# A change to a kernel

A Trainium2 kernel in raw Bass. Each change is traced through the code before it is run; then its result is given, and at the end why.

## The inputs

From the reference program:

~~~python
kernel_name = 'mk_gnn_ffn_d1_gnn_r32_0107b0'
~~~

The reference program's inputs, by name, type and shape:

~~~text
x: float32 [625, 256]
src: int32 [20000]
dst: int32 [20000]
L0_gnn_W0: float32 [512, 256]
L0_gnn_b0: float32 [256]
L0_gnn_W1: float32 [512, 256]
L0_gnn_b1: float32 [256]
L0_gnn_W2: float32 [512, 256]
L0_gnn_b2: float32 [256]
L0_gnn_Wf: float32 [1024, 256]
L0_gnn_bf: float32 [256]
L0_ffn_Wg: float32 [256, 8]
L0_ffn_bg: float32 [8]
L0_ffn_W1: float32 [8, 256, 512]
L0_ffn_b1: float32 [8, 512]
L0_ffn_W2: float32 [8, 512, 256]
L0_ffn_b2: float32 [8, 256]
~~~

## The kernel

This version passes the check below. Parts that the changes do not touch are left out, as marked.

~~~python
import concourse.bass as bass
from concourse import mybir
from contextlib import ExitStack
import numpy as np
NODES = 625
EDGES = 20000
D = 256
LEVELS = 3
EXPERTS = 8
HID = 512
EPS = 1e-5
P = 128
NT = -(-NODES // P)
NPAD = NT * P
LAST = NODES - (NT - 1) * P
KC = D // P
HC = HID // P
EP = 125
ET = EDGES // EP
EH = 2
EQ = ET // EH
assert EP * ET == EDGES and EQ * EH == ET and EQ <= P
CT = 4
UNITS = ET // CT
UNROLL = 8
RING = 4
TURNS = UNITS // UNROLL
PANES = 4
TURN_W = (9, 10, 13, 17, 19)
CHUNKS = UNROLL + 2 * (UNITS - UNROLL)
KSLOT = NT * max(TURN_W) * CT
SPLIT = 3 * P
SPLIT_CHUNK = UNROLL + 2 * (UNITS - 2 * UNROLL)
def chunks_of(u):
    if u < UNROLL:
        return [(u, 0, CT)]
    k = UNROLL + 2 * (u - UNROLL)
    return [(k, 0, CT // 2), (k + 1, CT // 2, CT // 2)]
def chunks_before(u):
    return chunks_of(u)[0][0] if u < UNITS else CHUNKS
def turn_of_chunk(k):
    return 0 if k < UNROLL else 1 + (k - UNROLL) // (2 * UNROLL)
WD = 36
GRING = 2
AW = NPAD + WD
MAX_PASSES = -(-NODES // WD)
LOW = 32
KEY = 1024
assert 2 * CT * EP < 4096
assert GRING * NT * WD * CT <= RING * KSLOT
WARM_GATE, WARM_ROUTE, WARM_GATHER = 6, 22, 14
ROUND = float(2 ** 30)
NOT_PICKED = 4096.0
MAX_TILES = (2 * NODES + EXPERTS * (P - 1)) // P
MAX_PAIRS = MAX_TILES // 2
SLOT_TILES = 2 * (MAX_PAIRS + 2)
SPARE = NODES
FIXED = -(-2 * NODES // P)
AHEAD = 5
assert FIXED % 4 == 2 and SPARE + P <= NPAD + P
def build(nc, x, src, dst, W, B, Wf, bf, Wg, bg, W1, b1, W2, b2, out):
    f32, f32r = mybir.dt.float32, mybir.dt.float32r
    bf16, i32, i16, u32 = mybir.dt.bfloat16, mybir.dt.int32, mybir.dt.int16, mybir.dt.uint32
    ALU = mybir.AluOpType
    ACT = mybir.ActivationFunctionType
    AX = mybir.AxisListType
    ds = bass.ds
    ctx = ExitStack()
    with ctx:
        def sb(name, shape, dt, scope=ctx):
            return scope.enter_context(nc.sbuf_tensor(name, shape, dt))
        def sem(name):
            return ctx.enter_context(nc.semaphore(name))
# ... lines 74 to 91 left out
        x2_rows = nc.dram_tensor("x2_rows", (NPAD + P, D), f32, kind="Internal").ap()
# ... lines 93 to 143 left out
        ffn = ExitStack()
# ... lines 145 to 163 left out
        slot_1 = sb("slot_1", [P, 2, NT], f32, ffn)
        slot_i = sb("slot_i", [P, 2, NT], i32, ffn)
        tile_pos_i = sb("tile_pos_i", [P, 2, 2, NT], i32, ffn)
        tile_pos = sb("tile_pos", [P, 2, 2, NT], bf16, ffn)
        place_0 = sb("place_0", [P, NT], f32, ffn)
        place_1 = sb("place_1", [P, NT], f32, ffn)
        from_1 = sb("from_1", [P, 2, NT], f32, ffn)
        in_1 = sb("in_1", [P, 2, NT], f32, ffn)
        in_tile = sb("in_tile", [P, 2, SLOT_TILES, NT], bf16, ffn)
        tile_start = sb("tile_start", [1, SLOT_TILES], f32, ffn)
        tile_no = sb("tile_no", [P, SLOT_TILES], bf16, ffn)
        row_part = sb("row_part", [P, 2, NT], bf16, ffn)
        iota_pos = sb("iota_pos", [P, P, 2 * NT], bf16, ffn)
        hot_place = sb("hot_place", [P, P, 2 * NT], bf16, ffn)
        row_in_tile = sb("row_in_tile", [P, 2, 2, SLOT_TILES, NT], bf16, ffn)
        spare_row = sb("spare_row", [P, 1], f32, ffn)
        unused = sb("unused", [P, SLOT_TILES], f32, ffn)
        row_high = sb("row_high", [P, SLOT_TILES], f32, ffn)
        row_1 = sb("row_1", [P, SLOT_TILES], f32, ffn)
        row_of = sb("row_of", [P, SLOT_TILES], i32, ffn)
        past = sb("past", [1, SLOT_TILES, EXPERTS], f32, ffn)
        owner = sb("owner", [1, SLOT_TILES + 1], f32, ffn)
        owner_i = sb("owner_i", [1, SLOT_TILES + 1], i32, ffn)
        pairs_i = sb("pairs_i", [1, 2], i32, ffn)
        iota_p = sb("iota_p", [P, P], f32, ffn)
        hot_slot = sb("hot_slot", [P, 2, NT, P], f32, ffn)
        x2_f = sb("x2_f", [P, NT, D], f32, ffn)
        xg = sb("xg", [P, FIXED + 2, D], f32, ffn)
        row_put = sb("row_put", [P, 2], i32, ffn)
        row_get = sb("row_get", [P, 2], i32, ffn)
        xt = sb("xt", [P, KC, 2 * P], f32, ffn)
        h_pre = sb("h_pre", [P, 2, HID], f32, ffn)
        h_act = sb("h_act", [P, 2, HID], f32, ffn)
        h_t = sb("h_t", [P, HC, P], f32, ffn)
        warm = sb("warm", [P, NT], f32, ffn)
        y_sb = sb("y_sb", [P, 4, D], f32, ffn)
        ffn.close()
        bank = [ctx.enter_context(nc.psum_tensor(f"bank{i}", [P, 512], f32)) for i in range(2)]
        cnt_ps = ctx.enter_context(nc.psum_tensor("cnt_ps", [P, 1024], f32))
        bank += [cnt_ps[:, 0:512], cnt_ps[:, 512:1024]]
        bank += [ctx.enter_context(nc.psum_tensor("bank4", [P, 512], f32))]
        g_ps = [ctx.enter_context(nc.psum_tensor(f"g_ps{i}", [P, 512], f32)) for i in range(3)]
        def g_tile(t):
            return g_ps[t // 2][:, (t % 2) * D:(t % 2) * D + D]
# ... lines 208 to 284 left out
        xc_t_ready = sem("xc_t_ready")
        score_ps = sem("score_ps")
        both_ready = sem("both_ready")
        prefix_ps = sem("prefix_ps")
        hot_ready = sem("hot_ready")
        gathered = sem("gathered")
        x2_f_done = sem("x2_f_done")
        x2_stored = sem("x2_stored")
        get_taken = sem("get_taken")
        put_taken = sem("put_taken")
        x_got = [sem(f"x_got{b}") for b in range(FIXED + 2)]
        x_t_done = sem("x_t_done")
        scattered = sem("scattered")
        xt_ready = sem("xt_ready")
        up_done = sem("up_done")
        pre_ready = sem("pre_ready")
        act_ready = sem("act_ready")
        t_done = sem("t_done")
        h_t_ready = sem("h_t_ready")
        down_done = sem("down_done")
        y_ready = sem("y_ready")
        experts_ready = sem("experts_ready")
        row_pairs_ready = sem("row_pairs_ready")
        row_ps = sem("row_ps")
        rows_ready = sem("rows_ready")
        pool_turn = sem("pool_turn")
        x1_stored = sem("x1_stored")
        all_scattered = sem("all_scattered")
        block = ctx.enter_context(nc.Block())
        x_rows = x[0:(NT - 1) * P, :].rearrange("(t p) d -> p t d", p=P)
        HALVES = [(0, 3 * P), (3 * P, NPAD)]
        Z_OUT = [(h, c) for h in range(2) for c in range(KC)]
        def part(i):
            (h, c) = Z_OUT[i]
            return slice(*HALVES[h]), c
        def xn_bank(i):
            (a, b) = HALVES[Z_OUT[i][0]]
            return (bank[2], bank[3], bank[4], g_ps[0])[i][:, 0:b - a]
        def z_bank(i):
            return bank[i][:, 0:HALVES[Z_OUT[i][0]][1] - HALVES[Z_OUT[i][0]][0]]
        def own0_bank(i):
            (a, b) = HALVES[Z_OUT[i][0]]
            return (g_ps[0], bank[4])[i % 2][:, 0:b - a]
        def ys_bank(l, t):
            return bank[(4, 2, 3, 2, 3)[t] if l == 0 else (4, 2, 3)[t % 3]][:, 0:D]
        COLS = [slice(0, SPLIT), slice(SPLIT, NPAD)]
        def gather_ps(h):
            return (bank[0], g_ps[1])[h][:, 0:D].rearrange("p (k s) -> p k s", k=KC)
        def pairs(eng):
            return eng.value_load(pairs_i[0:1, 0:1], min_val=1, max_val=MAX_PAIRS - FIXED // 2)
        def odd_tile(eng):
            return eng.value_load(pairs_i[0:1, 1:2], min_val=0, max_val=1)
        def experts_of(kind, a, b):
            _, ids = nc.values_load_multi_w_load_instructions(
                owner_i[0:1, a:b], engines=(kind,), min_val=0, max_val=EXPERTS - 1,
                skip_runtime_bounds_check_because="a count of at most EXPERTS, cut to EXPERTS - 1 just above")
            return ids
        def xc_bank(t):
            return (bank[0], bank[1], g_ps[0], g_ps[1], bank[0])[t][:, 0:D]
        def up_bank(s):
            return (bank[1], g_ps[0])[s % 2]
        def expert_of(eng, s):
            return eng.value_load(owner_i[0:1, ds(s, 1)], min_val=0, max_val=EXPERTS - 1)
        def pane(k):
            return (bank[0], bank[1], g_ps[1], g_ps[2])[k % PANES][:, 0:NT * TURN_W[turn_of_chunk(k)]]
        def hot_keys(u, n=1):
            w, r = TURN_W[u // UNROLL], u % RING
            slots = hot_key[:].rearrange("p (r f) -> p r f", r=RING)
            return slots[:, r:r + n, 0:NT * w * CT].rearrange("p r (w i) -> p r w i", i=CT)
        def turn_keys(g):
            o = NT * sum(TURN_W[:g]) * CT
            return key_tables[:, o:o + NT * TURN_W[g] * CT].rearrange("p (n w i) -> p n w i", n=NT, i=CT)
        iota_key = key_tables[:, 0:NT * WD * CT].rearrange("p (f i) -> p f i", i=CT)
        gen_span = diag[:, 0:2, 0:UNITS]
        gen_width, gen_base_i = over[:, 0:UNITS], base_i[:, 0:UNITS]
        needed, widest, passes = flags[:, 0:MAX_PASSES], flags[:, CHUNKS:CHUNKS + 1], meta[:]
        def gen_keys():
            return hot_key[:, 0:GRING * NT * WD * CT].rearrange("p (r w i) -> p r w i", r=GRING, i=CT)
        def gen_pane(c):
            return bank[c % 2][:, 0:NT * WD].rearrange("p (n w) -> p n w", n=NT)
        def pass_count(eng):
            return eng.value_load(passes_i[0:1, 0:1], min_val=1, max_val=MAX_PASSES)
        def general(eng):
            return eng.value_load(meta_i[0:1, 0:1], min_val=0, max_val=1)
        def gen_start(eng, c):
            return eng.value_load(gen_base_i[0:1, ds(c, 1)], min_val=0, max_val=NPAD)
        def edge_cols(a):
            return bank[3 + a][0:EP, 0:ET].rearrange("p (j q) -> p q j", j=EH)
        def span_cols(a):
            return (bank[2], g_ps[0])[a][:, 0:EQ]
        @block.sync
        def _(sp):
            def load_weights(l):
                if l < LEVELS:
                    sp.dma_start(w_stage[:, 0:2, :, :],
                                 W[l].rearrange("(h k p) d -> p h k d", h=2, k=KC)).then_inc(w_in[l], 16)
                sp.dma_start(w_stage[:, 2, :, :],
                             Wf[l * D:(l + 1) * D, :].rearrange("(k p) d -> p k d", k=KC)).then_inc(w_in[l], 16)
            sp.dma_start(dst_nat[:], dst.rearrange("(q j e) -> q j e", j=EH, e=EP)).then_inc(dst_in, 16)
            sp.dma_start(src_nat[:], src.rearrange("(q j e) -> q j e", j=EH, e=EP)).then_inc(src_in, 16)
            sp.wait_ge(x_zeroed, 1)
            sp.dma_start(x_sb[:, 0:NT - 1, :], x_rows).then_inc(x_in, 16)
            sp.dma_start(x_sb[0:LAST, NT - 1, :], x[(NT - 1) * P:NODES, :]).then_inc(x_in, 16)
            load_weights(0)
            sp.wait_ge(b_zeroed, 1)
            for i, b in enumerate(B + [bf]):
                for row in (i, LOW + i):
                    sp.dma_start(b_rows[row:row + 1, :], b.unsqueeze(0)).then_inc(small_in, 16)
            sp.dma_start(b0_col[:], B[0].rearrange("(k p) -> p k", k=KC), allow_slow_non_contiguous=True)\
                .then_inc(b0_in, 16)
            sp.dma_start(wg_sb[:], Wg.rearrange("(k p) e -> p k e", k=KC)).then_inc(ffn_w_in, 16)
            sp.dma_start(bg_bc[:], bg.partition_broadcast(P)).then_inc(ffn_w_in, 16)
            for e in range(EXPERTS):
                sp.dma_start(w1_sb[:, e, :, :], W1[e].rearrange("(k p) h -> p k h", k=KC)).then_inc(ffn_w_in, 16)
                sp.dma_start(w2_sb[:, e, :, :], W2[e].rearrange("(k p) d -> p k d", k=HC)).then_inc(ffn_w_in, 16)
            for l in range(1, LEVELS + 1):
                sp.wait_ge(w_split, l)
                load_weights(l)
                if l == 2:
                    sp.wait_ge(g_added, 1)
                    sp.wait_ge(ut_ready, 4)
                    sp.wait_ge(consts, 9)
                    for e in range(EXPERTS):
                        sp.dma_start(b1_bc[:, e, :], b1[e].partition_broadcast(P)).then_inc(b1_in, 16)
                    sp.dma_start(b2_bc[:], b2.rearrange("e d -> (e d)").partition_broadcast(P)
                                 .rearrange("p (e d) -> p e d", e=EXPERTS)).then_inc(b2_in, 16)
            sp.wait_ge(x1_ready, NT)
            sp.dma_start(out[0:(NT - 1) * P, :].rearrange("(t p) d -> p t d", p=P), x1_sb[:, 0:NT - 1, :])\
                .then_inc(x1_stored, 16)
            sp.dma_start(out[(NT - 1) * P:NODES, :], x1_sb[0:LAST, NT - 1, :]).then_inc(x1_stored, 16)
            sp.dma_start(out[SPARE:, :], x1_sb[:, 0, :]).then_inc(x1_stored, 16)
            sp.wait_ge(x2_f_done, NT)
            sp.dma_start(x2_rows[0:NPAD, :].rearrange("(t p) d -> p t d", p=P), x2_f[:]).then_inc(x2_stored, 16)
            sp.dma_start(x2_rows[NPAD:, :], x2_f[:, 0, :]).then_inc(x2_stored, 16)
            sp.wait_ge(experts_ready, 2)
            more = pairs(sp)
            is_odd = odd_tile(sp)
            for h in range(2):
                sp.wait_ge(x_got[h], more * 16 + 16)
            sp.wait_ge(scattered, more * 32 + is_odd * 16 + FIXED * 16)
            sp.sem_inc(all_scattered, 1)
        @block.gpsimd
        def _(pool):
            n = [0]
            def chain(ins):
                n[0] += 1
                ins.then_inc(pool_chain, 1)
                pool.wait_ge(pool_chain, n[0])
            pool.memset(x_sb[:, NT - 1, :], 0.0).then_inc(x_zeroed, 1)
            chain(pool.memset(ident[:], 0.0))
            pool.affine_select(out=ident[:], in_=ident[:], compare_op=ALU.not_equal, fill=1.0, base=0,
                               pattern=[[-1, P]], channel_multiplier=1).then_inc(consts, 1)
            pool.iota(count_lo[:], pattern=[[1, P]], base=0, channel_multiplier=0,
                      allow_small_or_imprecise_dtypes=True).then_inc(consts, 1)
            pool.iota(count_key[:], pattern=[[KEY, NT], [1, max(TURN_W)]], base=0, channel_multiplier=0,
                      allow_small_or_imprecise_dtypes=True).then_inc(consts, 1)
            pool.memset(ones_sq[:].bitcast(f32), 1.0).then_inc(consts, 1)
# ... lines 442 to 447 left out
            pool.memset(ones_bf[:], 1.0).then_inc(consts, 1)
            pool.iota(steps[:], pattern=[[WD, MAX_PASSES]], base=0, channel_multiplier=0,
                      allow_small_or_imprecise_dtypes=True).then_inc(consts, 1)
            pool.memset(a_f[:], 0.0).then_inc(a_zeroed, 1)
            chain(pool.memset(tri_bf[:], 0.0))
            pool.affine_select(out=tri_bf[:], in_=tri_bf[:], compare_op=ALU.is_ge, fill=1.0, base=0,
                               pattern=[[-1, P]], channel_multiplier=1).then_inc(consts, 1)
            pool.wait_ge(consts, 1)
            chain(pool.tensor_tensor(row_mask[:], ident[:, 0:LEVELS + 1], ident[:, LOW:LOW + LEVELS + 1], ALU.add))
# ... lines 457 to 463 left out
            chain(pool.tensor_tensor(shift[:], mv[:, :, 0], rstd[:], ALU.mult))
            pool.tensor_scalar(shift[:], shift[:], -1.0, None, ALU.mult).then_inc(rstd_ready, 1)
            pool.wait_ge(small_in, 16 * 2 * (LEVELS + 1))
            chain(pool.tensor_copy(b_split[:], b_rows[:]))
# ... lines 468 to 470 left out
            for l in range(1, LEVELS):
                pool.tensor_tensor(b_level[:, l - 1, :], b_split[:].bitcast(f32),
                                   row_mask[:, l:l + 1].broadcast_to((P, D)), ALU.mult).then_inc(b_ready, 1)
            def split_weights(l):
                r = l % 2
# ... lines 476 to 492 left out
                pool.wait_ge(pool_chain, n[0])
                pool.sem_inc(w_split, 1)
            pool.wait_ge(span_read, 2)
            pool.wait_ge(max_read, 2)
# ... lines 497 to 501 left out
            pool.tensor_scalar(flags[:, 2 * CHUNKS - 2:], lo[:, SPLIT_CHUNK:SPLIT_CHUNK + 2], -1.0,
                               float(SPLIT - 1), ALU.mult, ALU.add).then_inc(flagged, 1)
            pool.wait_ge(a_added, 2 * NT)
            pool.iota(iota_key.rearrange("p (n w) i -> p n w i", n=NT),
                      pattern=[[KEY, NT], [1, WD], [0, CT]], base=0, channel_multiplier=0,
                      allow_small_or_imprecise_dtypes=True).then_inc(consts, 1)
            split_weights(1)
            for l in range(2, LEVELS + 1):
                split_weights(l)
            pool.wait_ge(x1_ready, NT)
            small = dict(allow_small_or_imprecise_dtypes=True)
            pool.iota(iota_e[:], pattern=[[0, NT], [1, EXPERTS]], base=0, channel_multiplier=0, **small)\
                .then_inc(ffn_consts, 1)
            pool.memset(round_off[:], -ROUND).then_inc(ffn_consts, 1)
            pool.memset(slot_end[:], 0.0).then_inc(ffn_consts, 1)
            pool.wait_ge(ffn_consts, 3)
            pool.affine_select(out=iota_e[:], in_=iota_e[:], compare_op=ALU.is_ge, fill=-1.0, base=NODES - 1,
                               pattern=[[-P, NT], [0, EXPERTS]], channel_multiplier=-1).then_inc(ffn_consts, 1)
            pool.iota(iota_p[:], pattern=[[1, P]], base=1, channel_multiplier=0, **small).then_inc(ffn_consts, 1)
            pool.iota(tile_start[:], pattern=[[P, SLOT_TILES]], base=0, channel_multiplier=0, **small)\
                .then_inc(ffn_consts, 1)
            pool.iota(tile_no[:], pattern=[[1, SLOT_TILES]], base=1, channel_multiplier=0, **small).then_inc(ffn_consts, 1)
            pool.iota(row_part[:, 0, :], pattern=[[1, NT]], base=0, channel_multiplier=0, **small).then_inc(ffn_consts, 1)
            pool.iota(row_part[:, 1, :], pattern=[[0, NT]], base=1, channel_multiplier=1, **small).then_inc(ffn_consts, 1)
            pool.iota(spare_row[:], pattern=[[0, 1]], base=SPARE + 1, channel_multiplier=1, **small).then_inc(ffn_consts, 1)
            pool.iota(iota_pos[:], pattern=[[1, P], [0, 2 * NT]], base=0, channel_multiplier=0, **small)\
                .then_inc(ffn_consts, 1)
            pool.wait_ge(rows_ready, 1)
            pool.wait_ge(x2_stored, 32)
            def gather(b, rows):
                pool.indirect_dma_start(
                    out=xg[:, b, :], out_offset=None, in_=x2_rows,
                    in_offset=bass.IndirectOffsetOnAxis(ap=rows, axis=0)).then_inc(x_got[b], 16)
            def scatter(b, rows):
                pool.indirect_dma_start(
                    out=out, out_offset=bass.IndirectOffsetOnAxis(ap=rows, axis=0),
                    in_=y_sb[:, b, :], in_offset=None, compute_op=ALU.add).then_inc(scattered, 16)
            for s in range(2, AHEAD):
                gather(s, row_of[:, s:s + 1])
            pool.wait_ge(x1_stored, 48)
            for s in range(FIXED):
                if s:
                    pool.wait_ge(scattered, s * 16)
                pool.wait_ge(y_ready, s + 1)
                scatter(s % 4, row_of[:, s:s + 1])
                if AHEAD + s < FIXED + 4:
                    gather((AHEAD + s) % (FIXED + 2), row_of[:, AHEAD + s:AHEAD + s + 1])
            more = pairs(pool)
            is_odd = odd_tile(pool)
            def next_put(s, h):
                pool.tensor_copy(row_put[:, h:h + 1], row_of[:, ds(s, 1)]).then_inc(put_taken, 1)
            def late_scatter(s, h, n_late):
                pool.wait_ge(put_taken, n_late)
                pool.wait_ge(y_ready, s + 1)
                pool.wait_ge(scattered, s * 16)
                pool.sem_inc(pool_turn, 1)
                scatter(2 + h, row_put[:, h:h + 1])
            pool.tensor_copy(row_put[:, 0:1], row_of[:, FIXED:FIXED + 1]).then_inc(put_taken, 1)
            with pool.Fori(0, more) as p:
                for h in range(2):
                    s = p * 2 + (FIXED + h)
                    late_scatter(s, h, p * 2 + (h + 1))
                    next_put(s + 1, 1 - h)
                    pool.wait_ge(x_t_done, s + 1)
                    pool.tensor_copy(row_get[:, h:h + 1], row_of[:, ds(s + 4, 1)]).then_inc(get_taken, 1)
                    pool.wait_ge(get_taken, p * 2 + (h + 1))
                    pool.sem_inc(pool_turn, 1)
                    gather(h, row_get[:, h:h + 1])
            with pool.If(is_odd > 0):
                late_scatter(more * 2 + FIXED, 0, more * 2 + 1)
        @block.scalar
        def _(act):
            act.wait_ge(consts, 1)
            act.activation(std[:], ident[:, 0:NT], ACT.Sqrt)
            act.activation(a_hi[:, 2:, :], ident[:, 0:1].unsqueeze(2).broadcast_to((P, NT - 2, AW)), ACT.Copy,
                           scale=0.0).then_inc(a_zeroed, 1)
            def key_table(g):
                w = TURN_W[g]
                act.copy(turn_keys(g), count_key[:, :, 0:w].unsqueeze(3).broadcast_to((P, NT, w, CT)))\
                    .then_inc(tables, 1)
            act.wait_ge(consts, 2)
            act.copy(iota_lo[:], count_lo[:].unsqueeze(2).broadcast_to((P, P, CT))).then_inc(tables, 1)
# ... lines 584 to 592 left out
            def chunk_starts(a):
                _, starts = nc.values_load_multi_w_load_instructions(
                    base_i[0:1, a:a + 8], engines=(mybir.EngineType.Activation,), min_val=0, max_val=NODES - 1,
                    skip_runtime_bounds_check_because="the least of a chunk's node numbers, which are below NODES")
                return starts
            def write_pair(g, a, starts):
                for k in (a, a + 1):
                    act.wait_ge(pane_done, k + 1)
                    if k >= 2:
                        act.wait_ge(a_written, k - 1)
                    act.copy((a_hi, a_f)[k % 2][:, :, ds(starts[k - a], TURN_W[g])],
                             pane(k).rearrange("p (n w) -> p n w", n=NT)).then_inc(a_written, 1)
            def write_chunks(g, a, b):
                for a in range(a, b, 8):
                    starts = chunk_starts(a)
                    for k in range(a, a + 8, 2):
                        write_pair(g, k, starts[k - a:k - a + 2])
# ... lines 610 to 615 left out
            def xn_row(t):
                act.activation(xn[:, t, :], x_sb[:, t, :], ACT.Identity, bias=shift[:, t:t + 1], scale=rstd[:, t:t + 1])\
                    .then_inc(xn_ready, 1)
            def w_upper(i):
                act.copy(w_hi[:, 0, :, i * D:(i + 1) * D], w_stage[:, (1, 0, 2)[i], :, :]).then_inc(w_hi_done, 1)
            def ht_upper(i):
                (h, c) = Z_OUT[i]
                act.wait_ge(xn_t_done, i + 1)
                a, b = HALVES[h]
                act.copy(ht_hi[:, c, a:b], xn_bank(i)).then_inc(ht_hi_done, 1)
            def own0_out(i):
                cols, c = part(i)
                act.wait_ge(own0_ps, i + 1)
                act.activation(z0[:, c, cols], own0_bank(i), ACT.Identity, bias=b0_col[:, c:c + 1])\
                    .then_inc(own0_ready, 1)
            def ys_upper(l, t):
                act.wait_ge(ys_done, l * NT + t + 1)
                if l == 0:
                    act.copy(ys_hi[:, t, :], ys_bank(l, t)).then_inc(ys_hi_done, 1)
                else:
                    act.activation(ys_hi[:, t, :], ys_bank(l, t), ACT.Copy, scale=rdeg_col[:, t:t + 1])\
                        .then_inc(ys_hi_done, 1)
# ... lines 638 to 656 left out
            def write_units(g, u):
                starts = chunk_starts(chunks_before(u))
                for j in range(2):
                    write_pair(g, chunks_before(u) + 2 * j, starts[2 * j:2 * j + 2])
                return starts[4:]
            def write_rest(g, u, starts):
                for j in range(2):
                    write_pair(g, chunks_before(u) + 2 * j, starts[2 * j:2 * j + 2])
# ... lines 665 to 681 left out
            own0_out(3)
            def gen_write_turn(turn, g):
                for c in range(UNROLL):
                    start = gen_start(act, g * UNROLL + c)
                    act.wait_ge(gen_written, turn * UNROLL + (c + 2))
                    act.wait_ge(gen_done, turn * UNROLL + (c + 1))
                    act.copy(a_f[:, :, ds(start, WD)], gen_pane(c)).then_inc(gen_written, 1)
            act.wait_ge(meta_ready, 1)
            with act.If(general(act) > 0):
# ... lines 691 to 725 left out
            def x_transposed(s, h):
                act.wait_ge(x_t_done, s - 1)
                act.copy(xt[:, :, h * P:(h + 1) * P], bank[0][:, 0:D].rearrange("p (k s) -> p k s", k=KC))\
                    .then_inc(xt_ready, 1)
            def gelu(s, h):
                act.wait_ge(pre_ready, s + 1)
                act.activation(h_act[:, h, :], h_pre[:, h, :], ACT.Gelu).then_inc(act_ready, 1)
            def h_transposed(s):
                act.wait_ge(t_done, s + 1)
                act.copy(h_t[:], bank[2].rearrange("p (k s) -> p k s", k=HC)).then_inc(h_t_ready, 1)
            def x_gathered(h):
                act.wait_ge(gathered, h + 1)
                act.copy(xt[:, :, h * P:(h + 1) * P], gather_ps(h)).then_inc(xt_ready, 1)
# ... lines 739 to 759 left out
        def _(dve):
            n = [0]
            def mark(ins):
                n[0] += 1
                ins.then_inc(vec, 1)
            def wait_marked():
                dve.wait_ge(vec, n[0])
            def chain(ins):
                mark(ins)
                wait_marked()
# ... lines 770 to 780 left out
            def read_span(a, op, done):
                dve.tensor_reduce(span_bc[:, a, 0:UNROLL], span_cols(a)[:, 0:2 * UNROLL].rearrange("p (c h) -> p c h", h=2),
                                  AX.X, op).then_inc(done, 1)
                dve.tensor_copy(span_bc[:, a, UNROLL:], span_cols(a)[:, 2 * UNROLL:]).then_inc(done, 1)
            def relative_keys(t0, c0, c1):
                n_i = CT if c0 == 0 else CT // 2
                q0, q1 = t0 // EH, (t0 + (c1 - c0) * n_i) // EH
                rel = edge_rel[:, 1, t0:t0 + (c1 - c0) * n_i].rearrange("p (c q j) -> p c q j", c=c1 - c0, j=EH)
                key = edge_cols(1)[:, q0:q1, :].rearrange("p (c q) j -> p c q j", c=c1 - c0)
                lo = span_bc[0:EP, 0, c0:c1].unsqueeze(2).unsqueeze(3).broadcast_to((EP, c1 - c0, n_i // EH, EH))
                dve.tensor_tensor(rel, key, lo, ALU.subtract).then_inc(edge_col_done, 1)
# ... lines 792 to 828 left out
            chain(last)
            dve.tensor_scalar(var_eps[:], mv[:, :, 1], EPS, None, ALU.add).then_inc(var_ready, 1)
            dve.wait_ge(tables, 3)
            dve.wait_ge(edge_col_done, 3)
# ... lines 833 to 861 left out
            chain(dve.tensor_reduce(meta[:], flags[:], AX.X, ALU.max))
            dve.tensor_scalar(meta_i[:], meta[:], 0.0, None, ALU.is_ge).then_inc(meta_ready, 1)
            def ys_lower(l, t):
                dve.wait_ge(ys_hi_done, l * NT + t + 1)
                if l == 0:
                    dve.tensor_tensor(ys_lo[:, t, :], ys_bank(l, t), ys_hi[:, t, :].bitcast(f32),
                                      ALU.subtract).then_inc(ys_ready, 1)
                else:
                    dve.scalar_tensor_tensor(ys_lo[:, t, :], ys_bank(l, t), rdeg_col[:, t:t + 1],
                                             ys_hi[:, t, :].bitcast(f32), ALU.mult, ALU.subtract)\
                        .then_inc(ys_ready, 1)
            def add_halves(h, ready):
                dve.wait_ge(a_written, ready)
                for u in range(NT):
                    dve.tensor_tensor(a_hi[:, u, COLS[h]], a_hi[:, u, COLS[h]].bitcast(f32), a_f[:, u, COLS[h]],
                                      ALU.add).then_inc(a_added, 1)
# ... lines 878 to 892 left out
            def gen_windows():
                dve.tensor_tensor(edge_rel[:, 1, :].rearrange("p (c i) -> p c i", i=CT),
                                  edge_key[:].rearrange("p (c i) -> p c i", i=CT),
                                  gen_span[0:EP, 0, :].unsqueeze(2).broadcast_to((EP, UNITS, CT)), ALU.subtract)
                dve.tensor_copy(gen_base_i, gen_span[0:1, 0, :]).then_inc(gen_base, 1)
            def gen_hot_turn(turn, g):
                dve.tensor_copy(edge_turn[:], edge_rel[:, :, ds(g * (UNROLL * CT), UNROLL * CT)])\
                    .then_inc(gen_turn, 1)
                dve.wait_ge(gen_turn, turn + 1)
                for c in range(0, UNROLL, GRING):
                    dve.wait_ge(gen_free, turn * UNROLL + (c + GRING))
                    pair = edge_turn[:, :, c * CT:(c + GRING) * CT].rearrange("p a (c i) -> p a c i", i=CT)
                    dve.tensor_tensor(hot_lo[:, 0:GRING, :, :],
                                      iota_lo[0:EP].unsqueeze(1).broadcast_to((EP, GRING, P, CT)),
                                      pair[:, 0].unsqueeze(2).broadcast_to((EP, GRING, P, CT)), ALU.is_equal)
                    dve.tensor_tensor(gen_keys(),
                                      iota_key[0:EP].unsqueeze(1).broadcast_to((EP, GRING, NT * WD, CT)),
                                      pair[:, 1].unsqueeze(2).broadcast_to((EP, GRING, NT * WD, CT)), ALU.is_equal)\
                        .then_inc(gen_hot, GRING)
                dve.wait_ge(gen_hot, turn * UNROLL + UNROLL)
            with dve.If(general(dve) > 0):
                for a, op in ((0, ALU.min), (1, ALU.max)):
# ... lines 915 to 922 left out
                dve.wait_ge(gen_step, 6)
                dve.tensor_scalar(needed, steps[:], widest, None, ALU.is_le).then_inc(gen_step, 1)
                dve.wait_ge(gen_step, 7)
                dve.tensor_reduce(passes, needed, AX.X, ALU.add).then_inc(gen_step, 1)
# ... lines 927 to 946 left out
            def scale_own0(i):
                cols, c = part(i)
                dve.wait_ge(own0_ready, i + 1)
                dve.tensor_tensor(z0[:, c, cols], z0[:, c, cols], cnt_f[:, cols], ALU.mult).then_inc(own0_scaled, 1)
            def add_gathered(i):
                cols, c = part(i)
                dve.wait_ge(own0_scaled, i + 1)
                dve.wait_ge(z_done, i + 1)
                dve.tensor_tensor(z0[:, c, cols], z0[:, c, cols], z_bank(i), ALU.add).then_inc(z0_ready, 1)
            def ut_lower(l, i):
                cols, c = part(i)
                dve.wait_ge(ut_hi_done, 4 * l + i + 1)
                dve.scalar_tensor_tensor(ut_lo[:, c, cols], z0[:, c, cols] if l == 0 else z_bank(i), 0.0,
                                         ut_hi[:, c, cols].bitcast(f32), ALU.max, ALU.subtract).then_inc(ut_ready, 1)
# ... lines 961 to 987 left out
            for t in range(NT):
                same_bank = [u for u in range(NT) if u // 2 == t // 2]
                dve.wait_ge(g_done, same_bank[-1] + 1)
                dve.scalar_tensor_tensor(x1_sb[:, t, :], g_tile(t), rdeg_col[:, t:t + 1], x1_sb[:, t, :],
                                         ALU.mult, ALU.add).then_inc(x1_ready, 1)
                if t == same_bank[-1]:
                    dve.wait_ge(x1_ready, t + 1)
# ... lines 995 to 999 left out
            chain(last)
            dve.tensor_scalar(var_eps[:], mv[:, :, 1], EPS, None, ALU.add).then_inc(var_ready, 1)
            tokens = (P, NT, EXPERTS)
            dve.wait_ge(sum_ps, 1)
# ... lines 1004 to 1014 left out
            mark(dve.tensor_tensor(score[:], bank[4][:, 0:NT * EXPERTS].rearrange("p (t e) -> p t e", t=NT), mean_sum[:],
                                   ALU.subtract))
            dve.tensor_scalar(rstd[:], rstd_half[:], 2.0, None, ALU.mult).then_inc(shift_ready, 1)
            dve.scalar_tensor_tensor(shift[:], mv[:, :, 0], -2.0, rstd_half[:], ALU.mult, ALU.mult).then_inc(shift_ready, 1)
            wait_marked()
            chain(dve.tensor_tensor(score[:], score[:], bias_std[:], ALU.add))
# ... lines 1021 to 1044 left out
            def one_hot(h, place, a, b):
                dve.tensor_tensor(hot_slot[:, h, a:b, :], iota_p[:].unsqueeze(1).broadcast_to((P, b - a, P)),
                                  place[:, a:b].unsqueeze(2).broadcast_to((P, b - a, P)), ALU.is_equal)\
                    .then_inc(hot_ready, 1)
# ... lines 1049 to 1074 left out
            def add_b1(s, h, e):
                dve.wait_ge(up_done, s + 1)
                dve.tensor_tensor(h_pre[:, h, :], up_bank(h)[:, :], b1_bc[:, ds(e, 1), :], ALU.add).then_inc(pre_ready, 1)
            def add_b2(s, b, e):
                dve.wait_ge(down_done, s + 1)
                dve.tensor_tensor(y_sb[:, b, :], bank[3][:, 0:D], b2_bc[:, ds(e, 1), :], ALU.add).then_inc(y_ready, 1)
            dve.wait_ge(experts_ready, 2)
            e_of = experts_of(mybir.EngineType.DVE, 0, 2)
# ... lines 1083 to 1090 left out
            mark(dve.tensor_tensor(in_tile[:], tile_pos[:, 0].unsqueeze(2).broadcast_to(spread),
                                   tile_no[:].unsqueeze(1).unsqueeze(3).broadcast_to(spread), ALU.is_equal))
            dve.tensor_tensor(hot_place[:], iota_pos[:],
                              tile_pos[:, 1].rearrange("p k t -> p (k t)").unsqueeze(1).broadcast_to((P, P, 2 * NT)),
                              ALU.is_equal).then_inc(row_pairs_ready, 1)
            wait_marked()
            parts_of = (P, 2, 2 * SLOT_TILES, NT)
            dve.tensor_tensor(row_in_tile[:].rearrange("p c k s t -> p c (k s) t"),
                              in_tile[:].rearrange("p k s t -> p (k s) t").unsqueeze(1).broadcast_to(parts_of),
                              row_part[:].unsqueeze(2).broadcast_to(parts_of), ALU.mult).then_inc(row_pairs_ready, 1)
            e_of = e_of + experts_of(mybir.EngineType.DVE, 2, FIXED + 1)
            dve.wait_ge(row_ps, 1)
            high, low = bank[4][:, 0:SLOT_TILES], bank[4][:, SLOT_TILES:2 * SLOT_TILES]
            mark(dve.tensor_scalar(row_high[:], high, float(P), -1.0, ALU.mult, ALU.add))
            mark(dve.tensor_scalar(unused[:], low, 0.0, spare_row[:], ALU.is_equal, ALU.mult))
            wait_marked()
            mark(dve.tensor_tensor(row_1[:], row_high[:], low, ALU.add))
            wait_marked()
            dve.tensor_tensor(row_of[:], row_1[:], unused[:], ALU.add).then_inc(rows_ready, 1)
            add_b1(1, 1, e_of[1])
            dve.wait_ge(b2_in, 16)
            for s in range(FIXED):
                if s:
                    dve.wait_ge(act_ready, s)
                    add_b1(s + 1, (s + 1) % 2, e_of[s + 1])
                if s >= 4:
                    dve.wait_ge(scattered, 16 * (s - 3))
                add_b2(s, s % 4, e_of[s])
            more = pairs(dve)
            with dve.Fori(0, more) as p:
                for h in range(2):
                    s = p * 2 + (FIXED + h)
                    e_up = expert_of(dve, s + 1)
                    e_down = expert_of(dve, s)
                    dve.wait_ge(act_ready, s)
                    add_b1(s + 1, 1 - h, e_up)
                    dve.wait_ge(scattered, s * 16 - 16)
                    add_b2(s, 2 + h, e_down)
            with dve.If(odd_tile(dve) > 0):
                s = more * 2 + FIXED
                dve.wait_ge(scattered, s * 16 - 16)
                add_b2(s, 2, expert_of(dve, s))
        @block.tensor
        def _(pe):
            def exact3(out_, lhs, rhs, first, last):
                (lh, ll), (rh, rl) = lhs, rhs
                pe.matmul(out_, lh, rh, start=first, stop=False, skip_group_check=True)
                pe.matmul(out_, lh, rl, start=False, stop=False, skip_group_check=True)
                return pe.matmul(out_, ll, rh, start=False, stop=last, skip_group_check=True)
            def keep_clock(n):
                for _ in range(n):
                    pe.matmul(bank[3][:, 0:P], ones_bf[:], ones_bf[:], start=True, stop=True)
            pe.wait_ge(consts, 4)
# ... lines 1144 to 1151 left out
            def ys_product(l, t):
                r, cols, o = l % 2, slice(t * P, (t + 1) * P), ys_bank(l, t)
                (hi, lo) = (ht_hi, ht_lo) if l == 0 else (ut_hi, ut_lo)
                for k in range(KC):
                    last = exact3(o, (hi[:, k, cols], lo[:, k, cols]),
                                  (w_hi[:, r, k, 0:D], w_lo[:, r, k, 0:D]), k == 0, k == KC - 1)
                last.then_inc(ys_done, 1)
            def own0_product(i):
                cols, c = part(i)
                m = slice(D + c * P, D + (c + 1) * P)
                for k in range(KC):
                    last = exact3(own0_bank(i), (w_hi[:, 0, k, m], w_lo[:, 0, k, m]),
                                  (ht_hi[:, k, cols], ht_lo[:, k, cols]), k == 0, k == KC - 1)
                last.then_inc(own0_ps, 1)
            def g_product(l, t, hi, lo, first=False):
                r, cols = l % 2, slice(t * P, (t + 1) * P)
                for k in range(KC):
                    last = exact3(g_tile(t), (hi[:, k, cols], lo[:, k, cols]),
                                  (w_hi[:, r, k, 2 * D:], w_lo[:, r, k, 2 * D:]), first and t % 2 == 0 and k == 0,
                                  l in (0, LEVELS) and k == KC - 1)
                return last
            def sum_unit(u):
                if u % 2 == 0:
                    pe.wait_ge(hot_made, u + 2)
                for k, i0, n_i in chunks_of(u):
                    if k >= PANES:
                        pe.wait_ge(a_written, k - PANES + 1)
                    for i in range(i0, i0 + n_i):
                        last = pe.matmul(pane(k), hot_lo[:, u % RING, :, i], hot_keys(u)[:, 0, :, i],
                                         start=i == i0, stop=i == i0 + n_i - 1, skip_group_check=True)
                    last.then_inc(pane_done, 1)
            def sum_turn(g):
                for u in range(g * UNROLL, (g + 1) * UNROLL):
                    sum_unit(u)
# ... lines 1186 to 1205 left out
            def sum_pair(u):
                sum_unit(u)
                sum_unit(u + 1)
# ... lines 1209 to 1231 left out
            own0_product(3)
            def gen_sum_turn(turn, g):
                for c in range(UNROLL):
                    start = gen_start(pe, g * UNROLL + c)
                    pe.wait_ge(gen_written, turn * UNROLL + (c + 1))
                    if c % GRING == 0:
                        pe.wait_ge(gen_hot, turn * UNROLL + (c + GRING))
                    for i in range(CT):
                        last = pe.matmul(bank[c % 2][:, 0:NT * WD], hot_lo[:, c % GRING, :, i],
                                         gen_keys()[:, c % GRING, :, i], start=i == 0, stop=False, skip_group_check=True)
                    last.then_inc(gen_free, 1)
                    pe.wait_ge(gen_written, turn * UNROLL + (c + 2))
                    pe.matmul(gen_pane(c), ident[:], a_f[:, :, ds(start, WD)], start=False, stop=True,
                              skip_group_check=True).then_inc(gen_done, 1)
# ... lines 1246 to 1258 left out
            def degrees(ones, a_t):
                for u in range(NT):
                    pe.wait_ge(a_added, NT + u + 1)
                    for cols in parts:
                        last = pe.matmul(cnt_ps[:, cols], ones, a_t[:, u, cols], start=u == 0, stop=u == NT - 1,
                                         skip_group_check=True)
                last.then_inc(cnt_done, 1)
# ... lines 1266 to 1270 left out
            def gathered_sum(i, y_parts, a_t, first):
                cols, c = part(i)
                m = slice(c * P, (c + 1) * P)
                for u in range(NT):
                    for y in y_parts:
                        step = pe.matmul(z_bank(i), y[:, u, m], a_t[:, u, cols],
                                         start=first and u == 0 and y is y_parts[0],
                                         stop=u == NT - 1 and y is y_parts[-1], skip_group_check=True)
                step.then_inc(z_done, 1)
            def own_part(l, i, bias, cnt):
                cols, c = part(i)
                m = slice(c * P, (c + 1) * P)
                pe.matmul(z_bank(i), bias[:, l - 1, m], cnt[:, cols], start=True, stop=False, skip_group_check=True)
                for k in range(KC):
                    exact3(z_bank(i), (w_hi[:, l % 2, k, D + c * P:D + (c + 1) * P],
                                       w_lo[:, l % 2, k, D + c * P:D + (c + 1) * P]),
                           (ut_hi[:, k, cols], ut_lo[:, k, cols]), False, False)
            def add_h(l):
                for t in range(NT):
                    step = g_product(l, t, ut_hi, ut_lo, l == 1)
                step.then_inc(g_added, 1)
# ... lines 1292 to 1342 left out
            def x1_transposes(t):
                pe.wait_ge(x1_ready, t + 1)
                for k in range(KC):
                    last = pe.transpose(xc_bank(t)[:, k * P:(k + 1) * P], x1_sb[:, t, k * P:(k + 1) * P], ident[:])
                last.then_inc(xc_t_ps, 1)
            def gate(t):
                pe.wait_ge(xc_t_ready, t + 1)
                o = bank[4][:, t * EXPERTS:(t + 1) * EXPERTS]
                for k in range(KC):
                    last = pe.matmul(o, xc_t[:, k, t * P:(t + 1) * P], wg_sb[:, k, :], start=k == 0, stop=k == KC - 1,
                                     skip_group_check=True)
                return last
# ... lines 1355 to 1377 left out
            def gather(h):
                for t in range(NT):
                    if t in (0, 3):
                        pe.wait_ge(hot_ready, 3 if h else 1 + t // 3)
                    for k in range(KC):
                        last = pe.matmul(gather_ps(h)[:, k, :], x2_f[:, t, k * P:(k + 1) * P], hot_slot[:, h, t, :],
                                         start=t == 0 and k == 0, stop=t == NT - 1, skip_group_check=True)
                last.then_inc(gathered, 1)
            def up(s, h, e):
                pe.wait_ge(xt_ready, s + 1)
                for k in range(KC):
                    last = pe.matmul(up_bank(h)[:, :], xt[:, k, h * P:(h + 1) * P], w1_sb[:, ds(e, 1), k, :],
                                     start=k == 0, stop=k == KC - 1)
                last.then_inc(up_done, 1)
            def transpose_x(b, n_got):
                pe.wait_ge(x_got[b], n_got * 16)
                for k in range(KC):
                    last = pe.transpose(bank[0][:, k * P:(k + 1) * P], xg[:, b, k * P:(k + 1) * P], ident[:])
                last.then_inc(x_t_done, 1)
            def transpose_h(s, h):
                pe.wait_ge(act_ready, s + 1)
                for k in range(HC):
                    last = pe.transpose(bank[2][:, k * P:(k + 1) * P], h_act[:, h, k * P:(k + 1) * P], ident[:])
                last.then_inc(t_done, 1)
            def down(s, e):
                pe.wait_ge(h_t_ready, s + 1)
                for k in range(HC):
                    last = pe.matmul(bank[3][:, 0:D], h_t[:, k, :], w2_sb[:, ds(e, 1), k, :], start=k == 0,
                                     stop=k == HC - 1)
                last.then_inc(down_done, 1)
# ... lines 1408 to 1448 left out
_INS = ["x", "src", "dst"] + [f"L0_gnn_{n}" for n in ("W0", "b0", "W1", "b1", "W2", "b2", "Wf", "bf")] \
    + [f"L0_ffn_{n}" for n in ("Wg", "bg", "W1", "b1", "W2", "b2")]
def kernel(**inputs):
# ... lines 1452 to 1455 left out
    for name in _INS:
        a = np.ascontiguousarray(inputs[name])
        arrays[f"in_{name}"] = a
        ap[name] = nc.dram_tensor(f"in_{name}", a.shape, mybir.dt.from_np(a.dtype), kind="ExternalInput").ap()
    out = nc.dram_tensor("out_rows", (SPARE + P, D), mybir.dt.float32, kind="ExternalOutput").ap()
# ... lines 1461 to 1467 left out
~~~

## The check

Each version is built for the chip and then run in the instruction-level simulator with its race detector on. The run must end, and the outputs must be finite and agree with the reference within bounds. A version can fail by a data race, a semaphore race, a deadlock, NaN or inf, wrong values, a read of memory that it has not written, or a refusal by the build. The simulator fills memory that was never written with NaN and refuses most reads of bytes that still belong to an earlier tile.

## Change 1, to the kernel above

~~~diff
--- before.py
+++ after.py
@@ -185,6 +185,9 @@
         owner = sb("owner", [1, SLOT_TILES + 1], f32, ffn)
         owner_i = sb("owner_i", [1, SLOT_TILES + 1], i32, ffn)
         pairs_i = sb("pairs_i", [1, 2], i32, ffn)
+        turn_base = sb("turn_base", [1, SLOT_TILES], f32, ffn)
+        same_expert = sb("same_expert", [1, SLOT_TILES], f32, ffn)
+        turn_i = sb("turn_i", [1, SLOT_TILES], i32, ffn)
         iota_p = sb("iota_p", [P, P], f32, ffn)
         hot_slot = sb("hot_slot", [P, 2, NT, P], f32, ffn)
         x2_f = sb("x2_f", [P, NT, D], f32, ffn)
@@ -294,7 +297,10 @@
         put_taken = sem("put_taken")
         x_got = [sem(f"x_got{b}") for b in range(FIXED + 2)]
         x_t_done = sem("x_t_done")
-        scattered = sem("scattered")
+        scattered = [sem(f"scattered{h}") for h in range(2)]
+        turn_base_ready = sem("turn_base_ready")
+        same_ready = sem("same_ready")
+        turn_ready = sem("turn_ready")
         xt_ready = sem("xt_ready")
         up_done = sem("up_done")
         pre_ready = sem("pre_ready")
@@ -343,6 +349,8 @@
             return (bank[0], bank[1], g_ps[0], g_ps[1], bank[0])[t][:, 0:D]
         def up_bank(s):
             return (bank[1], g_ps[0])[s % 2]
+        def other_turn(eng, s):
+            return eng.value_load(turn_i[0:1, ds(s, 1)], min_val=16, max_val=16 * SLOT_TILES)
         def expert_of(eng, s):
             return eng.value_load(owner_i[0:1, ds(s, 1)], min_val=0, max_val=EXPERTS - 1)
         def pane(k):
@@ -421,7 +429,9 @@
             is_odd = odd_tile(sp)
             for h in range(2):
                 sp.wait_ge(x_got[h], more * 16 + 16)
-            sp.wait_ge(scattered, more * 32 + is_odd * 16 + FIXED * 16)
+            sp.wait_ge(scattered[0], more * 16 + is_odd * 16 + FIXED // 2 * 16)
+            sp.sem_inc(all_scattered, 1)
+            sp.wait_ge(scattered[1], more * 16 + FIXED // 2 * 16)
             sp.sem_inc(all_scattered, 1)
         @block.gpsimd
         def _(pool):
@@ -526,41 +536,52 @@
             pool.iota(spare_row[:], pattern=[[0, 1]], base=SPARE + 1, channel_multiplier=1, **small).then_inc(ffn_consts, 1)
             pool.iota(iota_pos[:], pattern=[[1, P], [0, 2 * NT]], base=0, channel_multiplier=0, **small)\
                 .then_inc(ffn_consts, 1)
+            pool.iota(turn_base[:].rearrange("p (k h) -> p k h", h=2), pattern=[[16, SLOT_TILES // 2], [16, 2]], base=0,
+                      channel_multiplier=0, **small).then_inc(turn_base_ready, 1)
             pool.wait_ge(rows_ready, 1)
             pool.wait_ge(x2_stored, 32)
             def gather(b, rows):
                 pool.indirect_dma_start(
                     out=xg[:, b, :], out_offset=None, in_=x2_rows,
                     in_offset=bass.IndirectOffsetOnAxis(ap=rows, axis=0)).then_inc(x_got[b], 16)
-            def scatter(b, rows):
+            def scatter(h, b, rows):
                 pool.indirect_dma_start(
                     out=out, out_offset=bass.IndirectOffsetOnAxis(ap=rows, axis=0),
-                    in_=y_sb[:, b, :], in_offset=None, compute_op=ALU.add).then_inc(scattered, 16)
+                    in_=y_sb[:, b, :], in_offset=None, compute_op=ALU.add).then_inc(scattered[h], 16)
             for s in range(2, AHEAD):
                 gather(s, row_of[:, s:s + 1])
             pool.wait_ge(x1_stored, 48)
             for s in range(FIXED):
-                if s:
-                    pool.wait_ge(scattered, s * 16)
+                if s == 3:
+                    pool.wait_ge(turn_ready, 1)
+                    turns = [other_turn(pool, v) for v in range(3, FIXED)]
+                if s >= 2:
+                    pool.wait_ge(scattered[s % 2], s // 2 * 16)
+                if s in (1, 2):
+                    pool.wait_ge(scattered[1 - s % 2], 16)
+                elif s:
+                    pool.wait_ge(scattered[1 - s % 2], turns[s - 3])
                 pool.wait_ge(y_ready, s + 1)
-                scatter(s % 4, row_of[:, s:s + 1])
+                scatter(s % 2, s % 4, row_of[:, s:s + 1])
                 if AHEAD + s < FIXED + 4:
                     gather((AHEAD + s) % (FIXED + 2), row_of[:, AHEAD + s:AHEAD + s + 1])
             more = pairs(pool)
             is_odd = odd_tile(pool)
             def next_put(s, h):
                 pool.tensor_copy(row_put[:, h:h + 1], row_of[:, ds(s, 1)]).then_inc(put_taken, 1)
-            def late_scatter(s, h, n_late):
+            def late_scatter(s, h, n_late, n_pairs):
+                turn = other_turn(pool, s)
                 pool.wait_ge(put_taken, n_late)
                 pool.wait_ge(y_ready, s + 1)
-                pool.wait_ge(scattered, s * 16)
+                pool.wait_ge(scattered[h], n_pairs * 16 + FIXED // 2 * 16)
+                pool.wait_ge(scattered[1 - h], turn)
                 pool.sem_inc(pool_turn, 1)
-                scatter(2 + h, row_put[:, h:h + 1])
+                scatter(h, 2 + h, row_put[:, h:h + 1])
             pool.tensor_copy(row_put[:, 0:1], row_of[:, FIXED:FIXED + 1]).then_inc(put_taken, 1)
             with pool.Fori(0, more) as p:
                 for h in range(2):
                     s = p * 2 + (FIXED + h)
-                    late_scatter(s, h, p * 2 + (h + 1))
+                    late_scatter(s, h, p * 2 + (h + 1), p)
                     next_put(s + 1, 1 - h)
                     pool.wait_ge(x_t_done, s + 1)
                     pool.tensor_copy(row_get[:, h:h + 1], row_of[:, ds(s + 4, 1)]).then_inc(get_taken, 1)
@@ -568,7 +589,7 @@
                     pool.sem_inc(pool_turn, 1)
                     gather(h, row_get[:, h:h + 1])
             with pool.If(is_odd > 0):
-                late_scatter(more * 2 + FIXED, 0, more * 2 + 1)
+                late_scatter(more * 2 + FIXED, 0, more * 2 + 1, more)
         @block.scalar
         def _(act):
             act.wait_ge(consts, 1)
@@ -1108,13 +1129,19 @@
             wait_marked()
             dve.tensor_tensor(row_of[:], row_1[:], unused[:], ALU.add).then_inc(rows_ready, 1)
             add_b1(1, 1, e_of[1])
+            dve.tensor_tensor(same_expert[:, 1:], owner[:, 1:SLOT_TILES], owner[:, 0:SLOT_TILES - 1], ALU.is_equal)\
+                .then_inc(same_ready, 1)
+            dve.wait_ge(turn_base_ready, 1)
+            dve.wait_ge(same_ready, 1)
+            dve.scalar_tensor_tensor(turn_i[:, 1:], same_expert[:, 1:], -16.0, turn_base[:, 1:], ALU.mult, ALU.add)\
+                .then_inc(turn_ready, 1)
             dve.wait_ge(b2_in, 16)
             for s in range(FIXED):
                 if s:
                     dve.wait_ge(act_ready, s)
                     add_b1(s + 1, (s + 1) % 2, e_of[s + 1])
                 if s >= 4:
-                    dve.wait_ge(scattered, 16 * (s - 3))
+                    dve.wait_ge(scattered[s % 2], 16 * (s // 2 - 1))
                 add_b2(s, s % 4, e_of[s])
             more = pairs(dve)
             with dve.Fori(0, more) as p:
@@ -1124,11 +1151,11 @@
                     e_down = expert_of(dve, s)
                     dve.wait_ge(act_ready, s)
                     add_b1(s + 1, 1 - h, e_up)
-                    dve.wait_ge(scattered, s * 16 - 16)
+                    dve.wait_ge(scattered[h], p * 16 + FIXED // 2 * 16)
                     add_b2(s, 2 + h, e_down)
             with dve.If(odd_tile(dve) > 0):
                 s = more * 2 + FIXED
-                dve.wait_ge(scattered, s * 16 - 16)
+                dve.wait_ge(scattered[0], more * 16 + FIXED // 2 * 16)
                 add_b2(s, 2, expert_of(dve, s))
         @block.tensor
         def _(pe):
~~~

### Trace

1. The hunks, in order.
- Three SBUF rows are added in `ffn`: `turn_base`, `same_expert` (f32) and `turn_i` (i32), each `[1, SLOT_TILES]`, 80 bytes per partition.
- `scattered` becomes two semaphores by tile parity. `turn_base_ready`, `same_ready` and `turn_ready` are added.
- `other_turn` loads `turn_i[s]` with bounds 16 to 320.
- The end of sync waits on both semaphores and increments `all_scattered` twice.
- On gpsimd there is an iota into `turn_base`. Scatter takes a parity, the fixed loop has two waits, and `late_scatter` waits on its own parity and on `turn`.
- On vector, `same_expert` and `turn_i` are computed, and the waits guarding `y_sb` use one parity.

2. Constants. `FIXED` = ceil(1250/128) = 10. `MAX_TILES` = 2266 // 128 = 17, `MAX_PAIRS` = 8, `SLOT_TILES` = 20, and `more` is 1 to 3. The largest late tile is 3*2 + 10 = 16, inside 20.

3. Are the turn values right? The iota pattern `[[16, 10], [16, 2]]` gives 16k + 16h for tile 2k + h. Tile 4 gets 32, and odd tiles 1 and 3 precede it, so 32 means both are done. Tile 5 gets 48, and even tiles 0, 2 and 4 precede it. The base therefore covers every earlier scatter of the other parity. With equal owners the value drops by 16, which leaves out exactly tile s-1. Tile 3 gives 16 or 32, within `min_val=16`. The arithmetic closes.

4. Who writes the new bytes? `turn_base` is written by Pool and waited for through `turn_base_ready`. `same_expert[:, 1:]` is written on vector and waited for through `same_ready`. `turn_i[:, 1:]` is covered by `pool.wait_ge(turn_ready, 1)` at s == 3, before any load. Element 0 is never read. `owner` is filled in omitted lines; `dve.wait_ge(experts_ready, 2)` precedes the read of it, and the slices end at 20 of 21. All operands are SBUF rows on partition 0, so no quadrant conflict arises.

5. Can the fixed loop hang? At s = 1 it waits `scattered[0] >= 16`; at s = 2 it waits `scattered[0] >= 16` and `scattered[1] >= 16`; at s = 3 it waits for `turn_ready`. Vector produces that before its `b2_in` wait, from an iota issued before Pool's `rows_ready` wait. At s = 9 the own-parity wait is 64, met by tiles 1, 3, 5 and 7. No cycle is visible.

6. Is `y_sb` reused too early? At s = 4 vector waits `scattered[0] >= 16`, so scatter 0 is done. At s = 9 it waits `scattered[1] >= 48`, which covers tiles 1, 3 and 5, and slot 1 was last used by tile 5. At s = 10 it waits `scattered[0] >= 80`, covering tiles 0 to 8, and slot 2 was last used by 6. At s = 12 it waits 96, which covers tile 10. The odd tail waits `more * 16 + 80`. These close because scatters of one parity are serial.

7. Can a wait be met by the wrong increments? Each parity semaphore has one scatter in flight, since the next is issued only after the full count. The Trainium skill's DMA page warns about two DMAs in flight sharing one semaphore; here they do not share. The final totals are 5 + more + odd and 5 + more, matching the sync waits. `all_scattered` ends at 2; no printed line waits on it.

8. May two scatters overlap on `out`? Only tiles s-1 and s of one expert overlap. A node's two picks should name different experts, though the picking lines are omitted. An expert's tile s-1 is full when it also has tile s, so the spare rows belong to at most one of the two. By address the rows are disjoint for real tiles. Empty tiles (10 and 11 when only ten tiles exist) would both hit the spare rows, but that needs an unusual count. This place holds for ordinary data if accesses are compared by row.

9. What else did the removed wait guard? The old `late_scatter` had `pool.wait_ge(scattered, s * 16)`, meaning every scatter through s-1 was complete. Straight after it runs `next_put(s + 1, 1 - h)`, whose `pool.tensor_copy(row_put[:, h:h + 1], ...)` writes `row_put[:, 1 - h]`. That column is the offset operand of scatter s-1.

10. First trips by hand. At p = 0, h = 0, s = 10, scatter 10 reads its offsets from `row_put[:, 0]`, and `next_put(11, 1)` writes column 1, not yet used by a scatter. At h = 1, s = 11, the own wait is `scattered[1] >= 80` (tiles 1 to 9). The other wait is `turn_i[11]` = 96, or 80 when `owner[11] == owner[10]`. At 80 only tiles 0 to 8 are required. Scatter 11 is issued, then `next_put(12, 0)` overwrites `row_put[:, 0]` while scatter 10 may still be in flight.

11. Does another wait order it? `put_taken >= 2` counts copies only. `y_ready >= 12` comes from `add_b2(11, 3, ...)`, which waited on `scattered[1] >= 80`, not on scatter 10. The vector wait for scatter 10 (`scattered[0] >= 96`) belongs to tile 12, later than y_ready 12. `x_t_done` waits come after the copy and follow gathers. Nothing closes it.

12. Could queue order on Pool close it? A DMA issued there finishes asynchronously, and the skill's GPSIMD page says consecutive Pool instructions are no barrier between the cores. The skill does not say when the offsets are consumed. The code treats them as live until completion: `row_put` has two columns, and `row_get[:, h]` is rewritten only after `x_t_done` proves its earlier gather landed (tile 14's at s = 12, count 13, since tiles 0 and 1 skip that semaphore).

13. Is the path taken? 1250 picks over eight experts average 156 each, so most experts own two tiles, and neighbouring late tiles with one owner are likely: (10, 11), or (11, 12) with `next_put(13, 1)` against scatter 11. The loop runs at least once, so `next_put(12, 0)` always executes.

14. Forecast. Counts, bounds and `y_sb` hold. The main fault is the write of `row_put[:, 1 - h]` against the offset read of scatter s-1, unordered whenever the two tiles share an expert. Overlapping scatters on `out` are a lesser risk of the same class. A data race is expected; a pass remains possible if offsets count as consumed at issue.

Verdict before the run: it fails with a data race (chance of passing: 30 in 100).

### Result

The version failed with a data race.

~~~text
RaceCondition: Single-core race (core 0)
WRITE(row_put) without proper synchronization with prior op READ(row_put) that updates scattered0 to 96, but this WRITE only waited on scattered0 >= 80.
Prior Instruction I-480 :  PL DMACopy out=[dt.float32@out_rows_set:[[256, 753], [1, 256]]] in=[dt.float32@y_sb_set+512:[[1024, 128], [1, 256]], dt.int32@row_put_set:[[2, 128], [1, 1]], R[Pool_last_index_478]] queue=qPoolDynamic mode=Copy oob_is_err=True cce_op=AluOpType.add single_packet=False ant_dge_precooked=False  update:S[scattered0]+=16
Current Instruction I-522 :  PL TensorCopy out=[dt.int32@row_put_set:[[2, 128], [1, 1]]] in=[dt.int32@row_of_set:R[Pool_tmp_525][[20, 128], [1, 1]]]  update:S[put_taken]++1
~~~

## Trying a fix

Steps 9 to 11 found it. I-480 is scatter 10, raising `scattered0` to 96 while reading `row_put[:, 0]`; I-522 is `next_put(12, 0)`, covered only to 80. Its copy must wait for scatter s-1, after scatter s is issued, so both scatters may still overlap.

~~~diff
--- before.py
+++ after.py
@@ -583,4 +583,5 @@
                     s = p * 2 + (FIXED + h)
                     late_scatter(s, h, p * 2 + (h + 1), p)
+                    pool.wait_ge(scattered[1 - h], p * 16 + (FIXED // 2 + h) * 16)
                     next_put(s + 1, 1 - h)
                     pool.wait_ge(x_t_done, s + 1)
~~~

For h = 0 the wait asks for 80 + 16p on `scattered[1]`, for h = 1 for 96 + 16p on `scattered[0]`: scatter s-1 each time. That scatter is already issued, so no cycle arises, and no later increment of that parity precedes the wait. The tail makes no further copy. What remains is a second fault hidden behind this one, such as spare rows of `out` shared by overlapping scatters; a pass is likely. Chance of passing: 84 in 100.

The patched version passed the check.

The run confirms the ordering of `row_put` under the check; the patched version was not run on a chip. The patch cures the fault and keeps scatters s-1 and s overlapping. It gives up some freedom: the `row_get` copy and `gather` stand behind the new wait, so they too wait for scatter s-1. More `row_put` columns would be another place to mend, untested. The shared spare rows feared in the forecast raised no report.

## Why change 1 failed

The deciding rule comes from the message: for the check, a DMA's read of its offset column counts as open until its semaphore update. A copy into that column therefore has to be ordered after the update of the scatter that used it.

Before the change, `pool.wait_ge(scattered, s * 16)` supplied this, since it covered every scatter through s-1. Leaving out tile s-1 for equal owners kept the order on `out` that the check asks for and dropped the one that it asks for on `row_put`.

Harm on a chip is unclear and was not tried.

The trace in hindsight. The forecast of a data race was right. Steps 9 to 11 decided it and hold for tile 11: the removed wait, the two values at tile 11, and the absence of another wait before `next_put(12, 0)` that covers scatter 10.

Two details are too wide. Steps 9 and 14 speak of every scatter s-1, but at s = 10 that is scatter 9, which takes its offsets from `row_of`; the patch's wait at p = 0, h = 0 therefore guards no column in use. Step 11 puts the `x_t_done` waits after the copy, but the one of s = 10 comes before `next_put(12, 0)`; it counts transposes of gathered tiles up to tile 12, whose gather was issued before scatter 10, and so does not cover scatter 10.

The result settles step 12's doubt for the checker, not for the chip. It also shows that the equal-owner branch, likely in step 13, was taken for tiles 10 and 11.

Step 8 rested on left-out lines for the picks and the owners of empty tiles. The patched version keeps that overlap of scatters on `out`, and the check accepted it on this data; it was not tried on a chip.

To carry over. When a wait on all earlier DMAs is relaxed to a wait on some of them, list every buffer those DMAs read, index columns included, and every buffer they write. Then find what now orders each rewrite of the former and each later use of the latter.
